# A change to a kernel

A Trainium2 kernel in raw Bass. Each change is traced through the code before it is run; then its result is given, and at the end why.

## The inputs

From the reference program:

~~~python
kernel_name = 'mk_gnn_preln_d2_gnn_r8_42a9e3'
~~~

The reference program's inputs, by name, type and shape:

~~~text
x: float32 [6250, 128]
src: int32 [106250]
dst: int32 [106250]
edge_attr_64: float32 [106250, 64]
edge_weight: float32 [106250]
L0_gnn_W: float32 [128, 128]
L0_gnn_b_lin: float32 [128]
L0_gnn_alpha: float32 [1, 4, 64]
L0_gnn_bias: float32 [128]
L1_gnn_We1: float32 [64, 128]
L1_gnn_be1: float32 [128]
L1_gnn_We2: float32 [128, 128]
L1_gnn_be2: float32 [128]
L1_gnn_Wt: float32 [1, 128]
L1_gnn_bt: float32 [128]
L1_gnn_Wn1: float32 [256, 128]
L1_gnn_bn1: float32 [128]
L1_gnn_Wn2: float32 [128, 128]
L1_gnn_bn2: float32 [128]
~~~

## The kernel

This version passes the check below. Parts that the changes do not touch are left out, as marked.

~~~python
from contextlib import ExitStack
import concourse.bass as bass
from concourse import mybir
from concourse.alu_op_type import AluOpType as ALU
P = 128
N = 6250
E = 106250
CH = 128
EC = 64
HEADS = 4
HC = CH // HEADS
SH = 2
NB = (N + P - 1) // P
NPAD = NB * P
UA = 3
UNITS_A = -(-NB // UA)
X_PARTS = [(0, 1), (1, 2), (2, 4), (4, 6), (6, 8), (8, 11), (11, 14), (14, UNITS_A)]
UB = 4
UNITS = -(-NB // UB)
TG = 4
GE = TG * P
RG = 8
HALF = RG // 2
GROUPS = -(-E // (GE * RG)) * RG
TILES = GROUPS * TG
ROUNDS = GROUPS // RG
EPAD = TILES * P
RT = RG * TG
ACCW = (N + P + P - 1) // P * P
BIG = 1.0e38
EPS = 1e-5
LCOL = 5
RW = CH + SH
FW = CH + HEADS
Q4 = P // TG
RING = 3 * RG
SPAN_SIZES = [HALF] + [RG] * (ROUNDS - 1) + [HALF]
SPANS = [(sum(SPAN_SIZES[:r]), z) for r, z in enumerate(SPAN_SIZES)]
TURNS = len(SPANS)
RAW_TURNS = 2
WCOL = 4 * SH * (RT + 2)
CARRY = WCOL + 2 * SH * (RT + 2)
RAW = sum(SPAN_SIZES[:RAW_TURNS]) * TG
WORK = UNITS_A + RAW // UA
ZERO_PARTS = 5
LINE_TILES = [g * TG for g in range(20, SPANS[TURNS - 1][0], 14)]
LINE_STEP = 15
LINE_TILES1 = [g * TG for g in range(LINE_STEP + 7, GROUPS, LINE_STEP)]
# ... lines 49 to 53 left out
ACT_BATCH = 16
# ... lines 55 to 59 left out
BATCH = 16
ENDS = [max(0, N - max(0, E - (g + 1) * GE)) // P if g < GROUPS - 1 else NB for g in range(GROUPS)]
FIRST_END = next(g for g in range(GROUPS) if ENDS[g] > 0)
PARTS = GROUPS - FIRST_END
CUTS = [0] + ENDS[FIRST_END:]
assert all(0 < y - x <= TG for x, y in zip(CUTS, CUTS[1:]))
LAST, CLOSE = TURNS - 1, TURNS - 2
STAGES = [0, SPANS[LAST][0] - FIRST_END, PARTS]
assert STAGES == [0, 9, 13] and SPANS[CLOSE][1] == RG
PART_SLOTS = 4
GP_MIXES = range(2, STAGES[1])
ACT_ROWS = 4
ACT_STEP = P // ACT_ROWS
ACT_TILES = [g * TG for g in range(ACT_STEP + 2, GROUPS, ACT_STEP)]
assert sum(SPAN_SIZES) == GROUPS and all(z % HALF == 0 for z in SPAN_SIZES)
def gnn_layers(nc, a, out, table1, table2, table3):
    fp32, bf16, i32 = mybir.dt.float32, mybir.dt.bfloat16, mybir.dt.int32
    ACT = mybir.ActivationFunctionType
    AX = mybir.AxisListType
    ds = bass.ds
    ctx = ExitStack()
    with ctx:
# ... lines 82 to 87 stand in the diff
        upper = [ctx.enter_context(nc.psum_tensor(f"bank{n}", [P, 512], fp32)) for n in range(4, 8)]
        bank = [pair[n // 2][:, n % 2, :] for n in range(4)] + [b[:, :] for b in upper]
        both_sums = [pair[n][:, :, :] for n in range(2)]
        row_sums = [bank[0], bank[2]]
        stat_sums = [bank[1], bank[3]]
        x_rows = sb("x_rows", [P, NB, CH])
        feat = sb("feat", [P, NB, FW])
# ... lines 95 to 97 left out
        acc_w = acc2[:, 1, :]
        ident = sb("ident", [P, P])
# ... lines 100 to 105 left out
        dst_first = sb("dst_first", [1, TILES], i32)
        index = sb("index", [P, TILES], i32)
        onehot = sb("onehot", [P, 2, TG, P])
# ... lines 109 to 114 stand in the diff
            rows0 = sb("rows0", [P, RING * TG, RW], st=st)
            spare = rows0[:, GROUPS % RING * TG:RING * TG, :].rearrange("p t c -> p (t c)")
            spare_after = GROUPS - GROUPS % RING
            sums_t, top, den = (spare[:, o * NB:(o + m) * NB].rearrange("p (b c) -> p b c", b=NB) for o, m in ((0, LCOL + SH), (8, HEADS), (12, HEADS)))
            parts = spare[:, 16 * NB:24 * NB].rearrange("p (k b c) -> p k b c", k=2, b=NB)
            part = spare[:, 24 * NB:24 * NB + PART_SLOTS * TG * CH].rearrange("p (k m c) -> p k m c", k=PART_SLOTS, c=CH)
# ... lines 121 to 149 left out
            edge_w = sb("edge_w", [P, 2, RT, LCOL], st=st)
# ... lines 151 to 169 left out
            x_in = [sem(f"x_in{c}") for c in range(len(X_PARTS))]
            w_in, alpha_in, blin_in, const_set, iota_done, sel_done = (
                sem(n) for n in ("w_in", "alpha_in", "blin_in", "const_set", "iota_done", "sel_done"))
            w_t, w_tc, blin_done, wa_done, wa_copied, ba_ready = (sem(n) for n in ("w_t", "w_tc", "blin_done", "wa_done", "wa_copied", "ba_ready"))
            moments_in, mean_done, std0_done, rstd_in, norm_done, normed_in, turned, copied, projected, rows_done, logits_in, table_out = (
                sem(n) for n in ("moments_in", "mean_done", "std0_done", "rstd_in", "norm_done", "normed_in", "turned", "copied", "projected", "rows_done",
                                 "logits_in", "table_out"))
            zero_done, w2_in, raw_idx_in, own_t, own_in = (sem(n) for n in ("zero_done", "w2_in", "raw_idx_in", "own_t", "own_in"))
            def starts(w):
                return min(w * UA, NB) if w < UNITS_A else (w - UNITS_A) * UA
            def size(w):
                return (NB - (UNITS_A - 1) * UA) if w == UNITS_A - 1 else UA
# ... lines 182 to 194 left out
                return bank[4 + w % 3][:, 0:size(w) * width(w)].rearrange("p (m n) -> p m n", n=width(w))
            def converted(r):
                last = (SPANS[r][0] + SPANS[r][1]) * TG
# ... lines 198 to 203 stand in the diff
                sem(n) for n in ("pen_ready", "pen_turned", "lg_kept", "lg_turned", "seg_ready", "ends_turned", "rows_ready", "carry_turned",
                                 "delta_ready", "spread", "shift_ready", "top_ready", "w_ready", "w_turned", "ew_ready", "factor_done"))
            oh0, scaled0, agg0, acc0 = (sem(n) for n in ("oh0", "scaled0", "agg0", "acc0"))
            half_in = [sem(f"half_in{s}") for s in range(RING // HALF)]
            line_in = [sem(f"line_in{s}") for s in range(LINE_SLOTS)]
            line_index_in = sem("line_index_in")
            act_row_in = [sem(f"act_row_in{s}") for s in range(2)]
            act_index0_in = sem("act_index0_in")
            sw_t, b_chain, e_in, e_done, s_t, cb_ready, ca_ready, owned, own, sums_kept, parted, mixed, gp_mixed, count_kept, tail_in = (
                sem(n) for n in ("sw_t", "b_chain", "e_in", "e_done", "s_t", "cb_ready", "ca_ready", "owned", "own", "sums_kept", "parted", "mixed", "gp_mixed",
                                 "count_kept", "tail_in"))
            def blocks_of(u):
                return slice(CUTS[u], CUTS[u + 1])
            def spread_of(u):
                return CUTS[u + 1] - CUTS[u]
            def heads(v):
                return v.rearrange("p b (h c) -> p b h c", c=HC)
            def per_head(v, u, n):
                return v[:, blocks_of(u), 0:n].unsqueeze(3).broadcast_to([P, spread_of(u), n, HC])
            def block_rows(b, u):
                return b[:, 0:spread_of(u) * P].rearrange("p (m c) -> p m c", c=CH)
            def stage(i):
# ... lines 226 to 242 stand in the diff
                elif u < GP_MIXES.start:
                    eng.wait_ge(mixed, u + 1)
                else:
# ... lines 246 to 252 left out
            def groups(r):
                return range(SPANS[r][0], SPANS[r][0] + SPANS[r][1])
            def gathered_until(g):
                own = [n for n in range((g // HALF + 1) * HALF * TG) if n // TG % RING // HALF == g % RING // HALF and n not in LINE_TILES and n not in ACT_TILES0 and n not in EMPTY]
# ... lines 257 to 259 left out
            def row_of(n):
                if n in LINE_TILES:
                    return rows_x[:, LINE_TILES.index(n) % LINE_SLOTS, :]
                if n in ACT_TILES0:
                    return rows_w[:, ACT_TILES0.index(n) % 2, :]
# ... lines 265 to 275 left out
            def first_sync(sp):
                def load_x(c):
                    u0, u1 = X_PARTS[c]
                    b0, b1 = u0 * UA, min(u1 * UA, NB)
                    sp.dma_start(x_rows[:, b0:b1, :], a["x"][b0 * P:b1 * P, :].rearrange("(b p) c -> p b c", p=P)).then_inc(x_in[c], 16)
                def halo(r):
                    at = sum(SH * pitch(q) for q in range(r))
                    sp.dma_start(dn[0:lines(r), r % 2, :], a["dst_halo"][at:at + lines(r), :]).then_inc(dn_in[r % 2], 16)
                regs = [sp.alloc_register(f"line{q}") for q in range(BATCH)]
                def line(j):
                    if j >= LINE_SLOTS:
                        sp.wait_ge(agg0, LINE_TILES[j - LINE_SLOTS] // TG + 1)
                    for o in range(0, P, BATCH):
                        sp.load(regs, line_index[0:1, j * P + o:j * P + o + BATCH])
                        for q, v in enumerate(regs):
                            row = sp.snap(v, min_val=0, max_val=N - 1)
                            sp.dma_start(rows_x[o + q:o + q + 1, j % LINE_SLOTS, :], table1[ds(row, 1), :]).then_inc(line_in[j % LINE_SLOTS], 16)
                sp.dma_start(index[:, 0:RAW], a["src_tile"][:, 0:RAW]).then_inc(raw_idx_in, 16)
                for c in range(len(X_PARTS)):
                    load_x(c)
                sp.dma_start(index[:, RAW:], a["src_tile"][:, RAW:]).then_inc(idx_in, 16)
                sp.dma_start(dst_first[:, :], a["dst_first"]).then_inc(first_in, 16)
                sp.dma_start(dst_int[:, :], a["dst_tile"]).then_inc(dst_in, 16)
                sp.dma_start(first_all[:, :], a["dst_first"].rearrange("o t -> (o t)").partition_broadcast(P)).then_inc(dst_in, 16)
# ... lines 300 to 316 left out
                for o in range(0, E % P, BATCH):
                    fill = min(BATCH, E % P - o)
                    sp.load(regs[0:fill], line_index[0:1, len(LINE_TILES) * P + o:len(LINE_TILES) * P + o + fill])
                    for q, v in enumerate(regs[0:fill]):
                        row = sp.snap(v, min_val=0, max_val=N - 1)
                        sp.dma_start(rows0[o + q:o + q + 1, SHORT % (RING * TG), :], table1[ds(row, 1), :]).then_inc(tail_in, 16)
                sp.wait_ge(w2_in, 32)
                for u in range(PARTS):
                    wait_mixed(sp, u)
                    sp.dma_start(table3[CUTS[u] * P:CUTS[u + 1] * P, :].rearrange("(b p) c -> p b c", p=P), x_rows[:, blocks_of(u), :]).then_inc(x1_out, 16)
            def first_gpsimd(gp):
# ... lines 328 to 330 left out
                gp.memset(ident[:, :], 0.0).then_inc(sel_done, 1)
                gp.wait_ge(sel_done, 1)
                gp.affine_select(out=ident[:, :], in_=ident[:, :], compare_op=ALU.not_equal, fill=1.0, base=0,
                                 pattern=[[-1, P]], channel_multiplier=1).then_inc(sel_done, 1)
                gp.memset(eps_col[:, :], EPS).then_inc(sel_done, 1)
                gp.wait_ge(raw_idx_in, 16)
                for n in range(RAW):
                    gp.indirect_dma_start(rows0[:, n, 0:CH], None, a["x"],
                                          bass.IndirectOffsetOnAxis(index[:, n:n + 1], 0)).then_inc(half_in[n // (TG * HALF)], 16)
                gp.wait_ge(idx_in, 16)
                gp.wait_ge(table_out, 16 * UNITS_A)
                for g in range(RAW // TG, GROUPS):
                    if g >= RING:
                        gp.wait_ge(agg0, g - RING + 1)
                    for n in range(g * TG, (g + 1) * TG):
                        if n not in LINE_TILES and n not in ACT_TILES0 and n not in EMPTY:
                            gp.indirect_dma_start(rows0[:, n % (RING * TG), :], None, table1,
                                                  bass.IndirectOffsetOnAxis(index[:, n:n + 1], 0)).then_inc(half_in[g % RING // HALF], 16)
                def own_product(u):
                    mine = feat[:, blocks_of(u), 0:SH * HC]
                    gp.wait_ge(cb_ready, stage_of(u) + 1)
                    gp.tensor_tensor(heads(mine), heads(mine), per_head(own_scale, u, SH), ALU.mult).then_inc(owned, 1)
                def own_term(u):
                    gp.wait_ge(owned, u + 1)
                    gp.tensor_tensor(x_rows[:, blocks_of(u), 0:SH * HC], x_rows[:, blocks_of(u), 0:SH * HC], feat[:, blocks_of(u), 0:SH * HC],
                                     ALU.add).then_inc(own, 1)
                def mix(u):
                    gp.wait_ge(parted, u + 1)
                    gp.wait_ge(own, u + 1)
                    gp.tensor_tensor(x_rows[:, blocks_of(u), :], x_rows[:, blocks_of(u), :], part[:, u % PART_SLOTS, 0:spread_of(u)],
                                     ALU.add).then_inc(gp_mixed, 1)
# ... lines 362 to 389 left out
                own_term(10)
                mix(8)
                own_product(12)
# ... lines 393 to 399 stand in the diff
                dve.memset(select_w[:, :, :], 0.0).then_inc(set_done, 1)
                dve.memset(edge_w[:, :, :, SH:SH + 1], 1.0).then_inc(set_done, 1)
                for z in sizes:
# ... lines 403 to 412 left out
                def statistics(w):
                    for c, (u0, u1) in enumerate(X_PARTS):
                        if w == u0:
                            dve.wait_ge(x_in[c], 16)
                    if w >= UNITS_A:
                        for s in range(starts(w) // (TG * HALF), (starts(w) + size(w) - 1) // (TG * HALF) + 1):
                            dve.wait_ge(half_in[s], 16 * TG * HALF)
# ... lines 420 to 430 left out
                def evacuate(w):
# ... lines 432 to 435 left out
                    dve.tensor_tensor(given(w), product(w), bias_ext[:, 0:width(w)].unsqueeze(1).broadcast_to([P, size(w), width(w)]),
                                      ALU.add).then_inc(rows_done, 1)
                    dve.wait_ge(rows_done, w + 1)
                    dve.scalar_tensor_tensor(given(w)[:, :, CH:], given(w)[:, :, CH:], 0.2, given(w)[:, :, CH:], ALU.mult, ALU.max).then_inc(logits_in, 1)
                for s in range(WORK + 4):
                    if s < WORK:
                        statistics(s)
                    if 1 <= s <= WORK:
# ... lines 444 to 449 stand in the diff
                dve.tensor_tensor(dst_rel[:, :], dst_int[:, :], first_all[:, :], ALU.subtract).then_inc(rel_done, 1)
                dve.wait_ge(bias_in, 16)
                dve.wait_ge(set_done, 5 + 2 * SH + 3 * len(sizes))
# ... lines 453 to 478 left out
                def scan_rows(r):
# ... lines 480 to 482 left out
                    note(dve.tensor_tensor_scan(fore[0:n, :], pen_f[0:n, :], bank[4][0:n, 0:P], -BIG, ALU.add, ALU.max))
                    settle()
                    dve.tensor_tensor_scan(seg_max[0:n, ::-1], pen_b[0:n, ::-1], fore[0:n, ::-1], -BIG, ALU.add, ALU.max).then_inc(seg_ready, 1)
                def scan_row_ends(r):
# ... lines 487 to 490 left out
                    dve.tensor_tensor_scan(runs[z][:, 0, :], pens[z][:, 0, :], edge_of[z][:, 0, :], -BIG, ALU.add, ALU.max).then_inc(rows_ready, 1)
                    dve.tensor_tensor_scan(runs[z][:, 1, ::-1], pens[z][:, 1, ::-1], edge_of[z][:, 1, ::-1], -BIG, ALU.add, ALU.max).then_inc(rows_ready, 1)
# ... lines 493 to 498 left out
                def full_maxima(r):
                    n = lines(r)
                    dve.wait_ge(carry_turned, r + 1)
                    note(dve.scalar_tensor_tensor(with_prev[0:n, :], head_pen[0:n, :], bank[5][0:n, CARRY:CARRY + 1], seg_max[0:n, :], ALU.add, ALU.max))
                    settle()
                    note(dve.scalar_tensor_tensor(top0[0:n, :], tail_pen[0:n, :], bank[5][0:n, CARRY + 1:CARRY + 2], with_prev[0:n, :], ALU.add, ALU.max))
                    settle()
# ... lines 506 to 513 stand in the diff
                    note(dve.tensor_scalar(acc_w[:, ds(at[0], 1)], acc_w[:, ds(at[0], 1)], factor_w[:, 0:1], None, ALU.mult))
                    settle()
                def mask(n):
                    dve.tensor_scalar(onehot[:, n // TG % 2, n % TG, :], iota_row[:, :], dst_rel[:, n:n + 1], None, ALU.is_equal).then_inc(oh0, 1)
                def add(n, v):
                    if n:
                        dve.wait_ge(acc0, n)
                    dve.tensor_tensor(acc2[:, :, ds(v, P)], acc2[:, :, ds(v, P)], both_sums[n // TG % 2][:, :, n % TG * P:(n % TG + 1) * P],
                                      ALU.add).then_inc(acc0, 1)
                def sum_group(g, at):
                    dve.wait_ge(agg0, g + 1)
                    for t in range(TG):
                        if g + 2 < GROUPS:
                            mask((g + 2) * TG + t)
                        add(g * TG + t, at[t])
# ... lines 529 to 540 left out
                    clear(3)
                    full_maxima(r)
                    clear(4)
                    dve.memset(acc2[SH * HC:, 0, NPAD:], 0.0).then_inc(zero_done, 1)
# ... lines 545 to 566 stand in the diff
                    dve.tensor_copy(count[:, s], sums_t[:, s, SH:SH + 1].rearrange("p b o -> p (b o)")).then_inc(count_kept, 1)
                def shares(i):
                    s = stage(i)
                    m = s.stop - s.start
                    dve.wait_ge(e_done, i + 1)
                    dve.tensor_tensor(den[:, s, 0:SH], sums_t[:, s, 0:SH], sum_scale[:, s, 0:SH], ALU.mult).then_inc(b_chain, 1)
                    link(dve.tensor_tensor(den[:, s, SH:], sums_t[:, s, SH:SH + 1].broadcast_to([P, m, SH]), sum_scale[:, s, SH:], ALU.mult))
                    linked[0] += 1
                    dve.wait_ge(b_chain, linked[0])
                    link(dve.tensor_tensor(den[:, s, :], den[:, s, :], own_scale[:, s, :], ALU.add))
# ... lines 577 to 579 left out
                def scaled_sums(u):
# ... lines 581 to 583 left out
                        wait_mixed(dve, u - PART_SLOTS)
                    dve.tensor_tensor(heads(part[:, u % PART_SLOTS, 0:spread_of(u)]), heads(block_rows(sum_bank(u), u)), per_head(sum_scale, u, HEADS),
                                      ALU.mult).then_inc(parted, 1)
                def mix(u):
# ... lines 588 to 619 stand in the diff
                        keep_row_penalties(LAST)
                    if k == logits_at:
                        scan_rows(LAST)
                    if k == ends_at:
# ... lines 624 to 635 stand in the diff
                shares(0)
                sum_group(g1, at[0:TG])
                scaled_sums(0)
                sum_group(g1 + 1, at[TG:2 * TG])
                scaled_sums(1)
                mix(0)
                n = (g1 + 2) * TG
                dve.wait_ge(agg0, g1 + 3)
                add(n, at[2 * TG])
                scaled_sums(2)
                add(n + 1, at[2 * TG + 1])
                mix(1)
# ... lines 648 to 664 stand in the diff
                scaled_sums(6)
                scaled_sums(7)
                scaled_sums(8)
# ... lines 668 to 676 left out
            def first_tensor(pe):
                pe.wait_ge(w_in, 16)
                pe.wait_ge(sel_done, 3)
                pe.transpose(bank[7][:, 0:P], w0[:, :], ident[:, :]).then_inc(w_t, 1)
# ... lines 681 to 685 left out
                def turn(w):
# ... lines 687 to 689 left out
                    for j in range(size(w)):
                        last = pe.transpose(row_sums[w % 2][:, j * P:(j + 1) * P], normed[:, w % 2, j, :], ident[:, :])
                    last.then_inc(turned, 1)
                def project(w):
# ... lines 694 to 698 left out
                    for j in range(size(w)):
                        last = pe.matmul(product(w)[:, j, :], feats_t[:, w % 2, j * P:(j + 1) * P], w0_ext[:, 0:width(w)], start=True, stop=True)
                    last.then_inc(projected, 1)
# ... lines 702 to 706 left out
                def turn_own(w):
# ... lines 708 to 712 left out
                    for j in range(size(w)):
                        last = pe.transpose(row_sums[w % 2][:, j * P:(j + 1) * P], feat[:, starts(w) + j, 0:CH], ident[:, :])
                    last.then_inc(own_t, 1)
# ... lines 716 to 718 left out
                def turn_penalties(r):
                    n, step = lines(r), SH * pitch(r)
                    pe.wait_ge(pen_ready, r + 1)
                    for way in range(2):
                        last = pe.transpose(bank[5][0:1, way * step:way * step + n], row_pen[0:n, way:way + 1], ident[0:n, 0:n])
                    last.then_inc(pen_turned, 1)
                def turn_logits(r):
                    n = lines(r)
                    pe.wait_ge(lg_kept, sum(len(ring_parts(q)) for q in range(r + 1)))
                    pe.transpose(bank[4][0:n, 0:P], lg_cols[SPANS[r][1]][:, 0:n], ident[:, :]).then_inc(lg_turned, 1)
                def turn_row_ends(r):
                    n, step = lines(r), SH * pitch(r)
                    pe.wait_ge(seg_ready, r + 1)
                    for way, col in enumerate((P - 1, 0)):
                        last = pe.transpose(bank[5][0:1, (2 + way) * step:(2 + way) * step + n], seg_max[0:n, col:col + 1], ident[0:n, 0:n])
                    last.then_inc(ends_turned, 1)
                def turn_carries(r):
                    n = lines(r)
                    pe.wait_ge(rows_ready, 2 * (r + 1))
                    for way in range(2):
                        last = pe.matmul(bank[5][0:n, CARRY + way:CARRY + way + 1], runs[SPANS[r][1]][:, way, 2 * way:2 * way + n], ident[0:1, 0:1], start=True, stop=True)
                    last.then_inc(carry_turned, 1)
                def spread_delta(r):
# ... lines 742 to 745 left out
                    for h in range(SH):
                        last = pe.matmul(bank[4][:, P + 1:P + 2], select_w[:, h, :], delta[:, 1, h:h + 1], start=(h == 0), stop=(h == SH - 1))
                    last.then_inc(spread, 1)
                def turn_weights(r):
                    n, step = lines(r), SH * pitch(r)
                    pe.wait_ge(w_ready, r + 1)
                    pe.transpose(bank[5][:, WCOL:WCOL + n], weights[0:n, 0, :], ident[0:n, 0:n])
                    pe.wait_ge(top_ready, r + 1)
                    pe.transpose(bank[5][:, WCOL + step:WCOL + step + n], weights[0:n, 1, :], ident[0:n, 0:n]).then_inc(w_turned, 1)
                def sum_group(r, g):
                    k = g - SPANS[r][0]
                    if k == 0:
                        pe.wait_ge(ew_ready, 2 * (r + 1))
                    pe.wait_ge(oh0, (g + 1) * TG)
                    if g >= 2:
                        pe.wait_ge(acc0, (g - 1) * TG)
                    for t in range(TG):
                        pe.matmul(stat_sums[g % 2][t * Q4:t * Q4 + LCOL, t * P:(t + 1) * P], edge_w[:, r % 2, k * TG + t, :], onehot[:, g % 2, t, :],
                                  start=True, stop=True)
                    if k == 0:
                        spread_delta(r)
                    pe.wait_ge(scaled0, (g + 1) * TG * SH)
# ... lines 768 to 789 stand in the diff
                turn_penalties(0)
                turn_logits(0)
                turn_row_ends(0)
                turn_carries(0)
                turn_weights(0)
                for r in range(1, LAST):
                    for k, g in enumerate(groups(r - 1)):
                        sum_group(r - 1, g)
                        if k == 1:
                            turn_penalties(r)
                    turn_logits(r)
                    turn_row_ends(r)
# ... lines 802 to 807 stand in the diff
                        turn_penalties(LAST)
                    if k == logits_at:
                        turn_logits(LAST)
# ... lines 811 to 820 left out
                g1 = SPANS[LAST][0]
                sum_group(LAST, g1)
                turn_sums(0)
                turn_sums(1)
                sum_group(LAST, g1 + 1)
                turn_sums(2)
                sum_group(LAST, g1 + 2)
                turn_sums(3)
                turn_stats(9)
                sum_group(LAST, g1 + 3)
# ... lines 831 to 835 left out
            def first_scalar(act):
# ... lines 837 to 843 left out
                def root(w):
                    if w == 0:
                        act.wait_ge(sel_done, 3)
# ... lines 847 to 849 left out
                def normalize(w):
# ... lines 851 to 853 left out
                    for j in range(size(w)):
                        at = w * UA + j
                        act.activation(normed[:, w % 2, j, :], taken(w)[:, j, :], ACT.Relu, scale=rstd0[:, at:at + 1],
                                       bias=shift0[:, at:at + 1]).then_inc(normed_in, 1)
# ... lines 858 to 869 left out
                act.activation(blin_rep[:, :], ident[:, :], ACT.Identity, bias=blin_col[:, 0:1], scale=0.0).then_inc(blin_done, 1)
# ... lines 871 to 887 left out
                def keep_logits(r):
# ... lines 889 to 892 left out
                    for g in groups(r)[::HALF]:
                        act.wait_ge(half_in[g % RING // HALF], gathered_until(g))
# ... lines 895 to 911 left out
                def halo(r):
                    at = sum(SH * pitch(q) for q in range(r))
                    act.wait_ge(dn_used, r - 1)
                    act.dma_start(dn[0:lines(r), r % 2, :], a["dst_halo"][at:at + lines(r), :]).then_inc(dn_in[r % 2], 16)
# ... lines 916 to 919 left out
                def keep_weights(r):
                    step = SH * pitch(r)
                    act.wait_ge(w_turned, r + 1)
                    for kind in range(2):
                        act.copy(edge_w[:, r % 2, 0:tiles(r), kind * (SH + 1):kind * (SH + 1) + SH].rearrange("p t h -> p h t"),
                                 bank[5][:, WCOL + kind * step:WCOL + (kind + 1) * step].rearrange("p (h n) -> p h n", h=SH)[:, :, 0:tiles(r)]).then_inc(ew_ready, 1)
# ... lines 926 to 934 left out
                regs = [act.alloc_register(f"line0_{q}") for q in range(ACT_BATCH)]
# ... lines 936 to 970 left out
        with ExitStack() as st:
# ... lines 972 to 1000 left out
            b_in, cleared, moments_done, mean1, std_done1, rstd_done, norm1, hrelu1, turned1_s, relu1_s, proj1, rows1 = (
                sem(n) for n in ("b_in", "cleared", "moments_done", "mean1", "std_done1", "rstd_done", "norm1", "hrelu1", "turned1_s", "relu1_s", "proj1", "rows1"))
            tail1_in = sem("tail1_in")
            table1_out = [sem(f"table1_out{q}") for q in range(PROJ_SLOTS)]
            gathered = [sem(f"gathered{k}") for k in range(RG1)]
            w1_in, base1, oh1, h1, r1, h2, gt, efd, z1, radd, r2, agg1, acc1 = (
                sem(n) for n in ("w1_in", "base1", "oh1", "h1", "r1", "h2", "gt", "efd", "z1", "radd", "r2", "agg1", "acc1"))
            ea_in = [sem(f"ea_in{h}") for h in range(2)]
            ts_in = [sem(f"ts_in{h}") for h in range(2)]
            line1_in = [sem(f"line1_in{h}") for h in range(LINE_SLOTS)]
            line_index1_in, line_added = sem("line_index1_in"), sem("line_added")
            f_done, o_done, o_out = sem("f_done"), sem("o_done"), sem("o_out")
            act_index_in, act_in = sem("act_index_in"), [sem(f"act_in{h}") for h in range(2)]
# ... lines 1014 to 1023 left out
            def held(u):
# ... lines 1025 to 1044 left out
            def second_sync(sp):
# ... lines 1046 to 1055 left out
                def load(q):
                    e0 = q * HALF * GE
                    if q >= 2:
                        sp.wait_ge(h1, HALF * (q - 1))
                        sp.wait_ge(gt, HALF * (q - 1))
                    sp.dma_start(ea[:, q % 2, :], a["ea_t"][:, e0:e0 + HALF * GE]).then_inc(ea_in[q % 2], 16)
                    sp.dma_start(ts[:, q % 2, :], a["ts"][e0:e0 + HALF * GE].partition_broadcast(P)).then_inc(ts_in[q % 2], 16)
                regs = [sp.alloc_register(f"line1_{q}") for q in range(BATCH)]
# ... lines 1064 to 1099 left out
                for i in range(PARTS):
# ... lines 1101 to 1104 left out
                    if full < b1:
                        sp.dma_start(out[full * P:N, :], x_rows[0:N - full * P, full, :]).then_inc(o_out, 16)
                sp.wait_ge(o_out, 16 * (PARTS + 1))
            def second_gpsimd(gp):
                def gather(g, table):
                    for t in range(TG):
                        n = g * TG + t
                        if n not in LINE_TILES1 and n not in ACT_TILES and n not in EMPTY:
                            gp.indirect_dma_start(rows[:, g % RG1, t, :], None, table,
                                                  bass.IndirectOffsetOnAxis(index[:, n:n + 1], 0)).then_inc(gathered[g % RG1], 16)
                gp.wait_ge(x1_out, 16 * PARTS)
# ... lines 1116 to 1130 left out
            def second_tensor(pe):
                def turn(u):
# ... lines 1133 to 1135 left out
                    for j in range(members(u)):
                        last = pe.transpose(bank[2 + u % 2][:, j * P:(j + 1) * P], normed_of(u)[:, j, :], ident[:, :])
                    last.then_inc(turned1_s, 1)
                def project(u):
# ... lines 1140 to 1142 left out
                    for j in range(members(u)):
                        last = pe.matmul(bank[4 + u % 2][:, j * P:(j + 1) * P], turned1[:, u % 2, j * P:(j + 1) * P], wn1a[:, :], start=True, stop=True)
                    last.then_inc(proj1, 1)
# ... lines 1146 to 1152 left out
                def first_product(g):
                    if g % HALF == 0:
                        pe.wait_ge(ea_in[g // HALF % 2], 16 * (g // RG + 1))
                    if g >= 2:
                        pe.wait_ge(r1, g - 1)
                    pe.matmul(bank[g % 2][:, :], we1[:, :], ea[:, g // HALF % 2, edges(g)], start=True, stop=True).then_inc(h1, 1)
# ... lines 1159 to 1163 left out
                def third_product(g):
# ... lines 1165 to 1169 left out
                    for t in range(TG):
                        last = pe.matmul(bank[4 + g % 2][:, t * P:(t + 1) * P], ef[:, g % 2, t * P:(t + 1) * P], wn1b[:, :], start=True, stop=True)
                    last.then_inc(z1, 1)
                def aggregate(g):
# ... lines 1174 to 1179 left out
                    for t in range(TG):
                        last = pe.matmul(bank[6 + g % 2][:, t * P:(t + 1) * P], msg[:, g % 2, t, :], onehot[:, g % 2, t, :], start=True, stop=True)
                    last.then_inc(agg1, 1)
                def last_product(s):
# ... lines 1184 to 1187 left out
                    for j, b in enumerate(range(CUTS[g - FIRST_END], CUTS[g - FIRST_END + 1])):
                        last = pe.matmul(bank[6 + g % 2][:, j * P:(j + 1) * P], acc[:, b * P:(b + 1) * P], wn2[:, :], start=True, stop=True)
                    last.then_inc(f_done, 1)
                skewed(((0, first_product), (1, second_product), (2, third_product), (3, aggregate)), last_product)
                last_product(GROUPS + 3)
            def second_scalar(act):
# ... lines 1194 to 1201 left out
                def normalize(u):
# ... lines 1203 to 1205 left out
                    for j in range(members(u)):
                        at = u * UB + j
                        act.activation(normed_of(u)[:, j, :], taken1(u)[:, j, :], ACT.Relu, scale=rstd1[:, at:at + 1],
                                       bias=shift1[:, at:at + 1]).then_inc(hrelu1, 1)
# ... lines 1210 to 1216 left out
                for u in range(PARTS):
# ... lines 1218 to 1233 left out
                def time_gate(g):
                    if g % HALF == 0:
                        act.wait_ge(ts_in[g // HALF % 2], 16 * (g // RG + 1))
                    if g >= 2:
                        act.wait_ge(efd, g - 1)
                    act.activation(gate[:, g % 2], ts[:, g // HALF % 2, edges(g)], ACT.Sigmoid, bias=bt[:, 0:1], scale=wt[:, 0:1]).then_inc(gt, 1)
# ... lines 1240 to 1244 left out
                regs = [act.alloc_register(f"line2_{q}") for q in range(ACT_ROWS)]
# ... lines 1246 to 1248 left out
                def fetch(s):
# ... lines 1250 to 1254 left out
                    act.load(regs, act_index[0:1, j * P + o:j * P + o + ACT_ROWS])
                    for q, v in enumerate(regs):
                        row = act.snap(v, min_val=0, max_val=N - 1)
                        act.dma_start(rows_z[o + q:o + q + 1, j % 2, :], table2[ds(row, 1), :]).then_inc(act_in[j % 2], 16)
                skewed(((0, relu_hidden), (0, time_gate), (2, relu_message)), fetch)
            def second_vector(dve):
                def statistics(u):
                    if u < UNITS:
                        last_unit = next(i for i in range(PARTS) if CUTS[i + 1] >= upto(u + 1))
# ... lines 1264 to 1273 left out
                def scale(u):
                    dve.wait_ge(std_done1, u + 1)
                    dve.reciprocal(rstd1[:, held(u)], std1[:, held(u)]).then_inc(rstd_done, 1)
                    dve.wait_ge(rstd_done, u + 1)
                    dve.scalar_tensor_tensor(shift1[:, held(u)], mean_var[:, held(u), 0:1].rearrange("p b o -> p (b o)"), -1.0, rstd1[:, held(u)],
                                             ALU.mult, ALU.mult).then_inc(norm1, 1)
                def evacuate(u):
# ... lines 1281 to 1283 left out
                    dve.tensor_tensor(given1(u), psum_rows(bank[4 + u % 2], u), bn1_all[:, :].unsqueeze(1).broadcast_to([P, members(u), CH]),
                                      ALU.add).then_inc(rows1, 1)
                dve.wait_ge(b_in, 16 * 2)
                for s in range(WORK1 + 4):
                    if s < WORK1:
                        statistics(s)
                    if 1 <= s <= WORK1:
                        scale(s - 1)
                    if s >= 4:
# ... lines 1293 to 1299 stand in the diff
                        dve.wait_ge(agg1, g - 1)
                    for t in range(TG):
                        q = g * TG + t
                        dve.tensor_scalar(onehot[:, g % 2, t, :], iota_row[:, :], dst_rel[:, q:q + 1], None, ALU.is_equal).then_inc(oh1, 1)
                def gated(g):
# ... lines 1305 to 1308 left out
                    dve.scalar_tensor_tensor(ef[:, g % 2], bank[2 + g % 2][:, :], be2[:, 0:1], gate[:, g % 2], ALU.add, ALU.mult).then_inc(efd, 1)
                def add_sender(g):
# ... lines 1311 to 1320 left out
                    if i is not None:
                        dve.wait_ge(act_in[i % 2], 16 * P * (i // 2 + 1))
                        dve.tensor_tensor(pre[:, g % 2, 0:1], z[:, 0:1], rows_z[:, i % 2:i % 2 + 1, :], ALU.add).then_inc(line_added, 1)
                        dve.wait_ge(line_added, sum(LINE_TILES1[q] < g * TG for q in range(len(LINE_TILES1))) + i + 1)
                        dve.tensor_tensor(pre[:, g % 2, 1:TG], z[:, 1:TG], rows[:, g % RG1, 1:TG], ALU.add).then_inc(radd, 1)
                    elif j is None:
                        dve.tensor_tensor(pre[:, g % 2], z, rows[:, g % RG1], ALU.add).then_inc(radd, 1)
                    else:
                        dve.wait_ge(line1_in[j % LINE_SLOTS], 16 * P * (j // LINE_SLOTS + 1))
# ... lines 1330 to 1343 stand in the diff
                def base(s):
                    b, k = divmod(s, HALF)
                    if b < NB and k == 0:
                        dve.tensor_tensor(x_rows[:, b, :], x_rows[:, b, :], feat[:, b, 0:CH], ALU.add).then_inc(base1, 1)
                    if b < NB and k == 2:
                        dve.wait_ge(base1, 2 * b + 1)
                        dve.scalar_tensor_tensor(x_rows[:, b, :], bn2_all[:, :], count[:, b:b + 1], x_rows[:, b, :], ALU.mult, ALU.add).then_inc(base1, 1)
                def output(s):
# ... lines 1352 to 1355 left out
                    if g == FIRST_END:
                        dve.wait_ge(base1, 2 * NB)
                    i = g - FIRST_END
                    m = CUTS[i + 1] - CUTS[i]
                    dve.wait_ge(f_done, i + 1)
                    dve.tensor_tensor(x_rows[:, closed(i), :], bank[6 + g % 2][:, 0:m * P].rearrange("p (m c) -> p m c", m=m), x_rows[:, closed(i), :],
                                      ALU.add).then_inc(o_done, 1)
                skewed(((2, masks), (1, gated), (2, add_sender), (3, add)), output)
                output(GROUPS + 3)
# ... lines 1365 to 1385 left out
def kernel(**inputs):
# ... lines 1387 to 1396 left out
    dst = padded(arr("dst"), (EPAD,), N)
# ... lines 1398 to 1401 left out
    feed = {
# ... lines 1403 to 1409 left out
        "dst_first": np.ascontiguousarray(dst.reshape(TILES, P)[:, 0]).reshape(1, TILES),
# ... lines 1411 to 1420 left out
    for name, v in feed.items():
        arrays[f"in_{name}"] = v
        aps[name] = nc.dram_tensor(f"in_{name}", v.shape, mybir.dt.from_np(v.dtype), kind="ExternalInput").ap()
    fp32 = mybir.dt.float32
    out = nc.dram_tensor("out_0", (N, CH), fp32, kind="ExternalOutput").ap()
    table1 = nc.dram_tensor("table1", (NPAD, RW), fp32, kind="Internal").ap()
    table2 = nc.dram_tensor("table2", (NPAD, CH), fp32, kind="Internal").ap()
# ... lines 1428 to 1430 left out
~~~

## The check

Each version is built for the chip and then run in the instruction-level simulator with its race detector on. The run must end, and the outputs must be finite and agree with the reference within bounds. A version can fail by a data race, a semaphore race, a deadlock, NaN or inf, wrong values, a read of memory that it has not written, or a refusal by the build. The simulator fills memory that was never written with NaN and refuses most reads of bytes that still belong to an earlier tile.

## Change 1, to the kernel above

~~~diff
--- before.py
+++ after.py
@@ -82,6 +82,10 @@
         ctx.enter_context(nc.allow_non_contiguous_dma(reason="columns of 128 numbers"))
         def sb(name, shape, dt=fp32, st=ctx):
             return st.enter_context(nc.sbuf_tensor(name, shape, dt))
+        def first_nodes(dve, name, g):
+            regs = [dve.alloc_register(f"{name}{g * TG + q}") for q in range(HALF * TG)]
+            dve.load(regs, dst_first[0:1, g * TG:(g + HALF) * TG])
+            return [dve.snap(v, donate=True, min_val=0, max_val=N) for v in regs]
         def sem(name):
             return ctx.enter_context(nc.semaphore(name))
         pair = [ctx.enter_context(nc.psum_tensor(f"pair{n}", [P, 2, 512], fp32)) for n in range(2)]
@@ -109,6 +113,7 @@
         count = sb("count", [P, NB])
         bn2_all = sb("bn2_all", [P, CH])
         wn2 = sb("wn2", [P, CH])
+        pick = sb("pick", [P, LCOL])
         x1_out = sem("x1_out")
         first_in, idx_in, dst_in, rel_done = (sem(n) for n in ("first_in", "idx_in", "dst_in", "rel_done"))
         with ExitStack() as st:
@@ -198,6 +203,7 @@
                 return UNITS_A + -(-last // UA)
             bias_in, biased, dn_used, set_done, sc = (
                 sem(n) for n in ("bias_in", "biased", "dn_used", "set_done", "sc"))
+            pick_done = sem("pick_done")
             dn_in = [sem(f"dn_in{q}") for q in range(2)]
             (pen_ready, pen_turned, lg_kept, lg_turned, seg_ready, ends_turned, rows_ready, carry_turned, delta_ready, spread, shift_ready,
              top_ready, w_ready, w_turned, ew_ready, factor_done) = (
@@ -226,17 +232,10 @@
                 return slice(CUTS[STAGES[i]], CUTS[STAGES[i + 1]])
             def stage_of(u):
                 return next(i for i in range(2) if u < STAGES[i + 1])
-            turns_taken = ["t0", "t1", "t2", "t3", "t4", "t5", "t6", "t7", "t8", "s0", "s1", "s2", "s3", "t9", "s4", "t10", "t11", "t12",
-                           "s5", "s6", "s7", "s8", "s9", "s10", "s11", "s12"]
-            first_sums = turns_taken.index("s0")
-            turn_bank = {}
-            for name in turns_taken:
-                at = len(turn_bank)
-                turn_bank[name] = 6 + at % 2 if at < first_sums else (7, 5, 6)[(at - first_sums) % 3]
-            def stat_bank(u):
-                return bank[turn_bank[f"t{u}"]]
+            picked = bank[7][:, 0:NB * LCOL].rearrange("p (b c) -> p b c", c=LCOL)
+            sum_banks = [6, 5, 6, 5] + [(0, 1, 6, 5)[u % 4] for u in range(PARTS - 4)]
             def sum_bank(u):
-                return bank[turn_bank[f"s{u}"]]
+                return bank[sum_banks[u]]
             def wait_mixed(eng, u):
                 if u in GP_MIXES:
                     eng.wait_ge(gp_mixed, u - GP_MIXES.start + 1)
@@ -393,7 +392,6 @@
                 own_term(11)
                 own_term(12)
             def first_vector(dve):
-                regs = [dve.alloc_register(f"first0_{q}") for q in range(HALF * TG)]
                 dve.memset(stat_sums[0][:, :], 0.0).then_inc(set_done, 1)
                 dve.memset(stat_sums[1][:, :], 0.0).then_inc(set_done, 1)
                 dve.memset(select[:, :, :], 0.0).then_inc(set_done, 1)
@@ -444,6 +442,8 @@
                         scale(s - 1)
                     if s >= 4:
                         evacuate(s - 4)
+                dve.wait_ge(sel_done, 3)
+                dve.tensor_reduce(pick[:, :], ident[:, :].rearrange("p (t c) -> p c t", t=TG)[:, 0:LCOL, :], AX.X, ALU.add).then_inc(pick_done, 1)
                 dve.wait_ge(iota_done, 4)
                 dve.wait_ge(first_in, 16)
                 dve.wait_ge(dst_in, 16 * 2)
@@ -506,8 +506,7 @@
                     dve.tensor_tensor(shifted[0:n, :], bank[4][0:n, 0:P], top0[0:n, :], ALU.subtract).then_inc(shift_ready, 1)
                     dve.tensor_tensor(weights[0:n, 1, :], top0[0:n, :], ends[0:n, :], ALU.mult).then_inc(top_ready, 1)
                 def first_of(g):
-                    dve.load(regs, dst_first[0:1, g * TG:(g + HALF) * TG])
-                    return [dve.snap(v, min_val=0, max_val=N) for v in regs]
+                    return first_nodes(dve, "first0_", g)
                 def rescale(r, at):
                     dve.wait_ge(factor_done, 2 * (r + 1))
                     note(dve.tensor_scalar(acc[:, ds(at[0], 1)], acc[:, ds(at[0], 1)], factor[:, 0:1], None, ALU.mult))
@@ -545,22 +544,20 @@
                 for n in range(2 * TG):
                     mask(n)
                 maxima(0)
-                at = first_of(0)
+                at = {0: first_of(0), HALF: first_of(HALF)}
                 dve.wait_ge(zero_done, 2 * ZERO_PARTS + 1)
                 dve.wait_ge(own_in, UNITS_A)
-                rescale(0, at)
+                rescale(0, at[0])
                 linked = [0]
                 def link(ins):
                     linked[0] += 1
                     ins.then_inc(b_chain, 1)
                     dve.wait_ge(b_chain, linked[0])
-                def gather_stats(u):
-                    dve.wait_ge(sw_t, u + 1)
-                    dve.tensor_reduce(sums_t[:, blocks_of(u), 0:LCOL], block_rows(stat_bank(u), u).rearrange("p b (t c) -> p b c t", t=TG)[:, :, 0:LCOL, :],
-                                      AX.X, ALU.add).then_inc(sums_kept, 1)
                 def maxima_of(i):
                     s = stage(i)
-                    dve.wait_ge(sums_kept, STAGES[i + 1])
+                    dve.wait_ge(sw_t, STAGES[i + 1])
+                    dve.tensor_copy(sums_t[:, s, 0:LCOL], picked[:, s, :]).then_inc(sums_kept, 1)
+                    dve.wait_ge(sums_kept, i + 1)
                     link(dve.tensor_tensor(top[:, s, :], sums_t[:, s, SH + 1:], logit[:, s, :], ALU.max))
                     dve.tensor_tensor(parts[:, 0, s, :], sums_t[:, s, SH + 1:], top[:, s, :], ALU.subtract).then_inc(e_in, 1)
                     dve.tensor_tensor(parts[:, 1, s, :], logit[:, s, :], top[:, s, :], ALU.subtract).then_inc(e_in, 1)
@@ -588,32 +585,31 @@
                     dve.wait_ge(parted, u + 1)
                     dve.wait_ge(own, u + 1)
                     dve.tensor_tensor(x_rows[:, blocks_of(u), :], x_rows[:, blocks_of(u), :], part[:, u % PART_SLOTS, 0:spread_of(u)], ALU.add).then_inc(mixed, 1)
+                def sum_half(k, g):
+                    if k % HALF == 1 and g + 2 * HALF - 1 < GROUPS:
+                        at[g + 2 * HALF - 1] = first_of(g + 2 * HALF - 1)
+                    sum_group(g, at[g - k % HALF][k % HALF * TG:(k % HALF + 1) * TG])
                 for r in range(1, LAST):
                     span = groups(r - 1)
                     for k, g in enumerate(span):
-                        if k and k % HALF == 0:
-                            at = first_of(g)
-                        sum_group(g, at[k % HALF * TG:(k % HALF + 1) * TG])
+                        sum_half(k, g)
                         if g < NB:
                             dve.tensor_tensor(x_rows[:, g, :], x_rows[:, g, :], bias_all[:, :], ALU.add).then_inc(biased, 1)
                         if k == 0:
                             penalties(r)
                         if k == 2:
                             keep_row_penalties(r)
-                    at = first_of(groups(r)[0])
                     scan_rows(r)
                     scan_row_ends(r)
                     full_maxima(r)
                     dve.wait_ge(acc0, (span[-1] + 1) * TG)
-                    rescale(r, at)
+                    rescale(r, at[groups(r)[0]])
                 dve.wait_ge(biased, NB)
                 dve.wait_ge(agg0, spare_after)
                 link(dve.tensor_copy(sums_t[:, :, LCOL:], logit[:, :, SH:]))
                 logits_at, ends_at, carries_at, _ = parts_after(LAST)
                 for k, g in enumerate(groups(CLOSE)):
-                    if k == HALF:
-                        at = first_of(g)
-                    sum_group(g, at[k % HALF * TG:(k % HALF + 1) * TG])
+                    sum_half(k, g)
                     if k == 0:
                         penalties(LAST)
                     if k == 2:
@@ -624,12 +620,8 @@
                         scan_row_ends(LAST)
                     if k == carries_at:
                         full_maxima(LAST)
-                    if k >= 1:
-                        gather_stats(k - 1)
                 g1 = SPANS[LAST][0]
-                at = first_of(g1)
-                gather_stats(7)
-                gather_stats(8)
+                at = at[g1]
                 maxima_of(0)
                 dve.wait_ge(acc0, g1 * TG)
                 rescale(LAST, at)
@@ -648,17 +640,13 @@
                 add(n + 2, at[2 * TG + 2])
                 scaled_sums(3)
                 add(n + 3, at[2 * TG + 3])
-                gather_stats(9)
                 n = (g1 + 3) * TG
                 dve.wait_ge(agg0, g1 + 4)
                 add(n, at[3 * TG])
                 scaled_sums(4)
                 add(n + 1, at[3 * TG + 1])
-                gather_stats(10)
                 add(n + 2, at[3 * TG + 2])
-                gather_stats(11)
                 add(n + 3, at[3 * TG + 3])
-                gather_stats(12)
                 maxima_of(1)
                 scaled_sums(5)
                 shares(1)
@@ -768,22 +756,19 @@
                     for t in range(TG):
                         last = pe.matmul(row_sums[g % 2][:, t * P:(t + 1) * P], row_of(g * TG + t)[:, 0:CH], onehot[:, g % 2, t, :], start=True, stop=True)
                     last.then_inc(agg0, 1)
-                def before_turn(name):
-                    held = [m for m in turns_taken[:turns_taken.index(name)] if turn_bank[m] == turn_bank[name]]
-                    if held:
-                        kind, u = held[-1][0], int(held[-1][1:])
-                        if kind == "t":
-                            pe.wait_ge(sums_kept, u + 1)
-                        else:
-                            pe.wait_ge(parted, u + 1)
                 def turn_stats(u):
-                    before_turn(f"t{u}")
+                    if u == STAGES[1]:
+                        pe.wait_ge(sums_kept, 1)
                     pe.wait_ge(acc0, (FIRST_END + u + 1) * TG)
-                    for j, b in enumerate(range(CUTS[u], CUTS[u + 1])):
-                        last = pe.transpose(stat_bank(u)[:, j * P:(j + 1) * P], acc_w[:, b * P:(b + 1) * P], ident[:, :])
+                    for b in range(CUTS[u], CUTS[u + 1]):
+                        last = pe.matmul(picked[:, b, :], acc_w[:, b * P:(b + 1) * P], pick[:, :], start=True, stop=True)
                     last.then_inc(sw_t, 1)
                 def turn_sums(u):
-                    before_turn(f"s{u}")
+                    held = [v for v in range(u) if sum_banks[v] == sum_banks[u]]
+                    if held:
+                        pe.wait_ge(parted, held[-1] + 1)
+                    elif sum_banks[u] < 2:
+                        pe.wait_ge(acc0, (GROUPS - 1) * TG)
                     for j, b in enumerate(range(CUTS[u], CUTS[u + 1])):
                         last = pe.transpose(sum_bank(u)[:, j * P:(j + 1) * P], acc[:, b * P:(b + 1) * P], ident[:, :])
                     last.then_inc(s_t, 1)
@@ -802,6 +787,7 @@
                     turn_carries(r)
                     turn_weights(r)
                 logits_at, ends_at, carries_at, weights_at = parts_after(LAST)
+                pe.wait_ge(pick_done, 1)
                 for k, g in enumerate(groups(CLOSE)):
                     sum_group(CLOSE, g)
                     if k == 1:
@@ -1293,7 +1279,7 @@
                         evacuate(s - 4)
                 dve.wait_ge(x1_out, 16 * PARTS)
                 dve.wait_ge(cleared, PARTS + 1)
-                regs = [dve.alloc_register(f"first1_{q}") for q in range(HALF * TG)]
+                at = {0: first_nodes(dve, "first1_", 0)}
                 dve.wait_ge(w1_in, 16 * 7)
                 def masks(g):
                     if g >= 2:
@@ -1330,14 +1316,12 @@
                         dve.tensor_tensor(pre[:, g % 2, 0:1], z[:, 0:1], rows_y[:, j % LINE_SLOTS:j % LINE_SLOTS + 1, :], ALU.add).then_inc(line_added, 1)
                         dve.wait_ge(line_added, j + sum(n < g * TG for n in ACT_TILES) + 1)
                         dve.tensor_tensor(pre[:, g % 2, 1:TG], z[:, 1:TG], rows[:, g % RG1, 1:TG], ALU.add).then_inc(radd, 1)
-                at = [None]
                 def add(g):
-                    if g % HALF == 0:
-                        dve.load(regs, dst_first[0:1, g * TG:(g + HALF) * TG])
-                        at[0] = [dve.snap(r, min_val=0, max_val=N) for r in regs]
+                    if g % HALF == 1 and g + HALF - 1 < GROUPS:
+                        at[g + HALF - 1] = first_nodes(dve, "first1_", g + HALF - 1)
                     dve.wait_ge(agg1, g + 1)
                     for t in range(TG):
-                        v = at[0][g % HALF * TG + t]
+                        v = at[g - g % HALF][g % HALF * TG + t]
                         if g or t:
                             dve.wait_ge(acc1, g * TG + t)
                         dve.tensor_tensor(acc[:, ds(v, P)], acc[:, ds(v, P)], bank[6 + g % 2][:, t * P:(t + 1) * P], ALU.add).then_inc(acc1, 1)
~~~

### Trace

1. Hunks in order.
- H1 adds `first_nodes`: each call allocates `HALF * TG` = 16 new DVE registers, loads them from `dst_first`, and snaps them with `donate=True`.
- H2 adds SBUF `pick` [128, 5].
- H3 adds semaphore `pick_done`.
- H4 replaces the `turn_bank` table with `picked` (bank 7, 49 × 5 = 245 columns) and `sum_banks`.
- H5 removes the shared `first0_` registers.
- H6 adds a DVE `tensor_reduce` from `ident` into `pick`.
- H7 makes `first_of` call `first_nodes`.
- H8 makes `at` a dict, removes `gather_stats`, and adds a copy from `picked` to `sums_t` in `maxima_of`. `sums_kept` now counts stages.
- H9 adds `sum_half` with a prefetch of registers.
- H10 and H11 remove the `gather_stats` calls.
- H12 makes `turn_stats` a matmul into `picked` and gives `turn_sums` new waits.
- H13 makes PE wait on `pick_done`.
- H14 and H15 use `first_nodes` in the second phase, one half ahead.

2. Constants. NB = 49. E / 4096 rounds up to 26, so GROUPS = 208, TILES = 832, ROUNDS = 26. SPANS are (0,4), (4,8), ..., (196,8), (204,4), so LAST = 26, CLOSE = 25 and g1 = 204. STAGES[1] = 9 gives FIRST_END = 195 and PARTS = 13. `sum_banks` = [6,5,6,5,0,1,6,5,0,1,6,5,0] for u = 0..12.

3. `pick`. Is it written before the first read, with the right values? `sel_done` reaches 3 after the memset, the `affine_select` and the `eps_col` memset; the new wait copies PE's `pe.wait_ge(sel_done, 3)`. The view `p (t c) -> p c t` with t = 4 gives c = 32, so pick[p, c] = 1 where p % 32 = c, for c < 5. The matmul gives out[node, c] = sum over p of acc_w[p, node] · pick[p, c], which is the old transpose followed by the sum over t. The matmul now also multiplies the other 108 partitions by 0; those come from the memset of `stat_sums` added into zeroed `acc2`, so they are finite. `pe.wait_ge(pick_done, 1)` precedes the CLOSE loop. The values agree.

4. Keys of `at`, first phase. Keys 0 and 4 are preset. Span 0: k = 1, g = 1 sets key 8. Span (4,8): k = 1, g = 5 sets 12; k = 5, g = 9 sets 16. `rescale(1)` needs key 4, `rescale(2)` key 12; both are present. CLOSE: g = 197 sets 204; g = 201 gives 208, which fails `< GROUPS`. `at[g1]` exists. In the second phase g = 1 sets 4 and g = 201 sets 204. No key is missing.

5. Registers. The first phase makes 52 calls of 16, so 832 named registers, and the second phase makes as many again. At most three sets (48 registers) are live at once in the first phase: current, next and prefetched. Whether the allocator reuses registers after their last use is not in the printed lines, and the Trainium skill does not say how many a sequencer has. This place stays open as a possible refusal, without evidence.

6. Bank 7 as `picked`. PE writes the columns of u = 0..8, then DVE copies after `dve.wait_ge(sw_t, 9)`. `turn_stats(9)` waits `sums_kept` 1, so PE does not write bank 7 during that copy. The second copy waits `sw_t` 13, after all writes. Each matmul has `start=True` on disjoint columns; the Trainium skill's page PSUM — Partial Sum Buffer states that this clears bits and leaves data, so earlier columns survive. Earlier users of bank 7 were already followed by t1 in that bank. The PE call sites of `turn_stats(0..8)` are left out. With the waits shown, bank 7 is ordered.

7. `turn_sums(0)` into bank 6. `held` is empty and 6 is not below 2, so there is no wait. Bank 6 was last used for `product(w)` in the first section, evacuated long before by DVE, and PE has since waited on `acc0` values that DVE raises later. In DVE order `rescale(LAST)` precedes `add` of g1, but does PE see it? Only through `acc0` (g1 − 1)·4 in `sum_group(LAST, g1)`, as before the change, and the blocks are read at the same point as before. Nothing new arises here.

8. `turn_sums(1)` into bank 5. Old table: `first_sums` = 9, so s0 → 7, s1 → 5, s2 → 6, s3 → 7. s1 was in bank 5 with `held` empty and no wait. The writer order is unchanged. Bank 5's last readers are `keep_weights(LAST)` on ACT, covered by `pe.wait_ge(ew_ready, 2 * (r + 1))` at k = 0 of `sum_group(LAST, g1)`, and `full_maxima(LAST)`, covered through `top_ready`. Both precede `turn_sums(1)`, which closes the question. u = 2 waits `parted` 1 and u = 3 waits `parted` 2.

9. `turn_sums(4)` into bank 0 and `turn_sums(5)` into bank 1. These are `row_sums[0]` and `stat_sums[0]`, the pair of even groups. The wait is `acc0` ≥ 207 · 4 = 828, which means all adds of groups 0..206 are done; 206 is the last even group. Group 207 uses pair 1, banks 2 and 3. The write after read is ordered. DVE reads bank 0 in `scaled_sums(4)` after a wait in left-out lines, presumably on `s_t`. Later reuse: u = 8 waits `parted` 5, u = 9 waits `parted` 6, u = 12 waits `parted` 9.

10. Do removed waits leave `acc` unordered for the transposes? Before, s4 followed t9 (`acc0` ≥ 205 · 4); now it waits 828, which is stronger. Parts up to 8 close at group 203. s9..s12 need groups 204..207; they follow t12 on PE, which waits `acc0` ≥ 208 · 4, if the left-out tail keeps the old order. `rescale(LAST)` touches the column of tile 816's first node, and the adds of g1 run on DVE while `turn_sums(0..1)` read earlier blocks, at unchanged positions.

11. Deadlock in the tail. DVE does the adds of group 206 (`acc0` 828) with `scaled_sums(2)` and `scaled_sums(3)` between them. `scaled_sums(3)` needs PE's s3, which needs `parted` 2, given earlier, and comes after `sum_group(g1 + 2)`. PE then runs t9 (`sums_kept` 1, `acc0` 820), `sum_group(207)` (`acc0` 824), s4 (`acc0` 828, reached by `add(n + 3)` before DVE waits on `agg0` 208). `scaled_sums(4)` then proceeds, the remaining adds give 832, t10..t12 run, `maxima_of(1)` gets `sw_t` 13. s5 waits 828; s6 waits `parted` 3, s7 `parted` 4. No cycle forms.

12. `sums_t` lives in `spare`. The first write by the new copy comes after `dve.wait_ge(agg0, spare_after)`. GROUPS % RING = 16, `spare_after` = 192. `dve.wait_ge(sums_kept, i + 1)` orders the copy before the `max`. The lines that keep `count` are partly left out; that copy stands on the same engine after the chain waits.

13. No printed line shows a certain fault. The riskiest new access is the transpose of s4 into bank 0, closed by `pe.wait_ge(acc0, (GROUPS - 1) * TG)`. The open risk is a refusal over registers from step 5. The forecast is a pass.

Verdict before the run: it passes the check (chance of passing: 62 in 100).

### Result

The version passed the check. It also gave the right result on a Trainium2 chip.

## Why change 1 passed

A near version failed with a data race:

~~~text
PsumBankConflict: PSUM bank conflict (core 0): DVE READ(bank4) and the earlier PE WRITE(bank4) both use PSUM bank 4, partitions 0-31, and nothing orders them: the earlier instruction is PE instruction #2197 and engine DVE is only synchronized with PE instructions through #2193.
Prior Instruction I-48941 :  PE Matmult out=[dt.float32@bank4_set+301:[[512, 128], [1, 5]]] in=[dt.float32@pick_set:[[5, 128], [1, 5]], dt.float32@acc2_set+7552:[[12800, 128], [1, 128]]] start_tensor_calc=True stop_tensor_calc=True tile_size=(128, 128) tile_position=(0, 0)  update:S[sw_t]++1
[cut]
~~~

From that version to this one:

~~~diff
--- before.py
+++ after.py
@@ -39,5 +39,4 @@
 TURNS = len(SPANS)
 RAW_TURNS = 2
-STAT_COL = 2 * P
 WCOL = 4 * SH * (RT + 2)
 CARRY = WCOL + 2 * SH * (RT + 2)
@@ -234,7 +233,8 @@
             def stage_of(u):
                 return next(i for i in range(2) if u < STAGES[i + 1])
-            picked = bank[4][:, STAT_COL:STAT_COL + NB * LCOL].rearrange("p (b c) -> p b c", c=LCOL)
+            picked = bank[7][:, 0:NB * LCOL].rearrange("p (b c) -> p b c", c=LCOL)
+            sum_banks = [6, 5, 6, 5] + [(0, 1, 6, 5)[u % 4] for u in range(PARTS - 4)]
             def sum_bank(u):
-                return bank[(7, 6, 5)[u % 3]]
+                return bank[sum_banks[u]]
             def wait_mixed(eng, u):
                 if u in GP_MIXES:
@@ -758,4 +758,6 @@
                     last.then_inc(agg0, 1)
                 def turn_stats(u):
+                    if u == STAGES[1]:
+                        pe.wait_ge(sums_kept, 1)
                     pe.wait_ge(acc0, (FIRST_END + u + 1) * TG)
                     for b in range(CUTS[u], CUTS[u + 1]):
@@ -763,6 +765,9 @@
                     last.then_inc(sw_t, 1)
                 def turn_sums(u):
-                    if u >= 3:
-                        pe.wait_ge(parted, u - 2)
+                    held = [v for v in range(u) if sum_banks[v] == sum_banks[u]]
+                    if held:
+                        pe.wait_ge(parted, held[-1] + 1)
+                    elif sum_banks[u] < 2:
+                        pe.wait_ge(acc0, (GROUPS - 1) * TG)
                     for j, b in enumerate(range(CUTS[u], CUTS[u + 1])):
                         last = pe.transpose(sum_bank(u)[:, j * P:(j + 1) * P], acc[:, b * P:(b + 1) * P], ident[:, :])
~~~

The fragile place is the PSUM bank that holds `picked`. The Trainium skill's page PSUM — Partial Sum Buffer states the rule: two engines on one bank × quadrant collide even at disjoint columns, so guarding goes by bank.

The near version put `picked` at `bank[4][:, STAT_COL:...]`, with `STAT_COL = 2 * P`. The message names a PE matmul of `pick` and `acc2` that updates `sw_t`, which is `turn_stats`. Its column 301 is 256 + 9 × 5, block 9, inside stage 0. The DVE read is cut from the message. It is likely one of the reads of `bank[4][0:n, 0:P]` in `scan_rows(LAST)` or `full_maxima(LAST)`, which run in the same CLOSE loop. The printed wait of `full_maxima` is on `carry_turned`, not `sw_t`; the waits of `scan_rows` are in left-out lines. Those reads also stand in the passing version, where `turn_stats` no longer writes bank 4.

`picked = bank[7][:, 0:NB * LCOL]` keeps it right, and `sum_banks` leaves 7 out, so the only printed DVE reads there in the tail are the two copies in `maxima_of`. They wait for `sw_t` 9 and 13. `pe.wait_ge(sums_kept, 1)` holds `turn_stats(9)` until the first copy ends; removing that wait alone was not run. The first sums moved to banks 0 and 1 (u = 4 and 5) wait for `acc0` 207 × 4 = 828, past group 206, their last reader.

The trace in hindsight. Step 6 decided it: in the tail bank 7 holds only `picked`, ordered by `sw_t` and `sums_kept`. Step 9 closed the second risk.

Step 7 is false in "Only through `acc0` (g1 − 1)·4": that value, 812, precedes `rescale(LAST)`, and 816 does too. The first printed `acc0` count after it is 820, awaited in `sum_group(LAST, g1 + 2)`. The step's conclusion stood on unchanged positions, not on that wait.

The result settles step 5: the build accepted the 832 named registers per phase. Steps 6, 9, 10, 11 and 12 rested partly on left-out call sites and waits; the pass bears them out.

To carry over. When a change gives a matmul a new PSUM output, list every other engine's access to that whole bank over the same period, not only to its columns. Then find the wait in each direction, also for the outputs displaced into other banks.
